# A change to a kernel

A Trainium2 kernel in raw Bass. Each change is traced through the code before it is run; then its result is given, and at the end why.

## The inputs

From the reference program:

~~~python
kernel_name = 'mk_gnn_preln_d2_gnn_r8_b9e438'
~~~

The reference program's inputs, by name, type and shape:

~~~text
x: float32 [6250, 128]
src: int32 [200000]
dst: int32 [200000]
edge_attr_64: float32 [200000, 64]
L0_gnn_W: float32 [128, 128]
L0_gnn_att: float32 [1, 4, 64]
L0_gnn_bias: float32 [128]
L1_gnn_W1: float32 [320, 256]
L1_gnn_b1: float32 [256]
L1_gnn_W2: float32 [256, 128]
L1_gnn_b2: float32 [128]
~~~

## The kernel

This version passes the check below. Parts that the changes do not touch are left out, as marked.

~~~python
from contextlib import ExitStack
import concourse.bass as bass
from concourse import mybir
F32 = mybir.dt.float32
BF16 = mybir.dt.bfloat16
I32 = mybir.dt.int32
F16 = mybir.dt.float16
ALU = mybir.AluOpType
ACT = mybir.ActivationFunctionType
X = mybir.AxisListType.X
P = 128
NODES, EDGES = 6250, 200000
D, HEADS, OC, ED, HID = 128, 4, 32, 64, 256
NB = -(-NODES // P)
NODES_P = NB * P
# ... lines 16 to 19 left out
BLK = P // 2
NBK = NODES_P // BLK
# ... lines 22 to 27 left out
F_SD, F_LOW, F_DLOW, F_DHIGH, F_IDX, REC = ED, ED + 4, ED + 5, ED + 6, ED + 7, ED + 8
FILL = 26
HF = HEADS + 1
HALF_ROW = 32
HG = G // 2
LK = HF * NB
# ... lines 34 to 54 left out
def freed(eng, sem, k, per=1):
    if not first(k, 2):
        eng.wait_ge(sem, (k - 1) * per)
class Chain:
    def __init__(self, eng, sem):
        self.eng, self.sem, self.n = eng, sem, 0
    def __call__(self, ins):
        self.n += 1
        ins.then_inc(self.sem, 1)
        self.eng.wait_ge(self.sem, self.n)
def row(ap, *dims):
    return ap.unsqueeze(1).to_broadcast(list(dims))
def col(ap, *dims):
    return ap.unsqueeze(len(dims) - 1).to_broadcast(list(dims))
def build(nc, x, src, dst, src_t, dst_t, ea, W, att, bias, W1, b1, W2, b2, out):
    dram = lambda name, shape, dt: nc.dram_tensor(name, shape, dt).ap()
# ... lines 71 to 75 left out
    h_d = dram("h_d", (NODES_P, D), F32)
    x2_d = dram("x2_d", (NODES_P, D), F32)
    q_d = dram("q_d", (NODES_P, HID), F32)
    src_v, dst_v = (a.rearrange("(p g j) -> p g j", p=P, j=G) for a in (src, dst))
    ea_v = ea.rearrange("(g p j) f -> g p j f", p=P, j=G)
    with ExitStack() as top:
        def sb(name, shape, dt, ctx=top):
            return ctx.enter_context(nc.sbuf_tensor(name, shape, dt))
        def pb(name, ctx, dt=F32):
            return ctx.enter_context(nc.psum_tensor(name, [P, 2048 // (4 if dt == F32 else 2)], dt))
        def sem(name):
            return top.enter_context(nc.semaphore(name))
# ... lines 88 to 105 left out
        with ExitStack() as edges:
# ... lines 107 to 118 left out
            with ExitStack() as ctx:
                FOUR = 4
                xs = sb("xs", [P, NB, D], F32, ctx)
                cent = sb("cent", [P, NB, D], F32, ctx)
                st = sb("st", [P, 4, NB], F32, ctx)
                hb = sb("hb", [P, D], F32, ctx)
                hT = sb("hT", [P, P], F32, ctx)
                hrow = sb("hrow", [P, D], F32, ctx)
                wx = sb("wx", [P, D + 2 * HEADS], F32, ctx)
# ... lines 128 to 145 left out
                s_in, s_int, s_iota = sem("inputs"), sem("ints_loaded"), sem("iota_ready")
# ... lines 147 to 157 left out
                def _(sp):
                    sp.dma_start(src_i[:, :, :], src_v).then_inc(s_int, 16)
                    sp.dma_start(xs[:, :, :], x.rearrange("(b p) d -> p b d", p=P)).then_inc(s_in, 16)
# ... lines 161 to 215 left out
                def _(v):
                    link = Chain(v, s_c)
# ... lines 218 to 223 left out
                    v.tensor_scalar(upper[:, :], part[:, 0:1], float(BLK), None, ALU.is_ge)
                    v.tensor_scalar(upper_col[:, :], iota[:, :], float(BLK), None, ALU.is_ge)
                    v.tensor_scalar(ident_b[:, :], iota[:, :], part[:, 0:1], None, ALU.is_equal)
                    v.tensor_scalar(not_below[:, :, :], row(iota[:, :], P, HG, P), part[:, 0:1], -3.0, ALU.is_ge, ALU.mult)
# ... lines 228 to 236 left out
                    v.tensor_scalar(in_half[:, :], upper[:, :], -float(BLK), part[:, 0:1], ALU.mult, ALU.add)
# ... lines 238 to 242 left out
                    v.tensor_scalar(mask[:, NB:LK].rearrange("p (h a) -> p h a", h=HEADS), row(pick[:, :], P, HEADS, NB),
# ... lines 244 to 258 left out
                    for s in range(2):
                        v.tensor_tensor(wa[:, s, :, :], wx[:, 0:D].rearrange("p (h c) -> p h c", h=HEADS),
                                        attb[:, :, s, :], ALU.mult)
                    link(v.memset(head[:, :, :], 0.0))
                    v.tensor_reduce(wx[:, D:D + 2 * HEADS], wa[:, :, :, :].rearrange("p s h c -> p (s h) c"),
                                    X, ALU.add).then_inc(s_wx, 1)
                    v.wait_ge(s_in, 16)
                    link(v.tensor_reduce(st[:, 0, :], xs[:, :, :], X, ALU.add))
                    link(v.tensor_scalar(st[:, 1, :], st[:, 0, :], 1.0 / D, None, ALU.mult))
                    v.tensor_tensor(cent[:, :, :], xs[:, :, :], col(st[:, 1, :], P, NB, D), ALU.subtract).then_inc(s_cent, 1)
# ... lines 269 to 278 left out
                    v.tensor_scalar(st[:, 3, :], st[:, 2, :], 1.0 / D, EPS, ALU.mult, ALU.add).then_inc(s_var, 1)
                    def onehot(g, par):
                        freed(v, s_hist, g)
                        tile = lambda a: a[:, bass.ds(g, 1), :].rearrange("p o j -> p (o j)")
                        v.tensor_tensor(oh_low[:, par, :, :], row(tile(low_src), P, P, G), iota_g[:, :, :], ALU.is_equal)
                        v.tensor_tensor(oh_high[:, par, :, :], col(tile(high_src), P, G, NB), row(iota_b[:, 0:NB], P, G, NB),
# ... lines 285 to 293 left out
                def _(pe):
                    def count(g, par, begin):
# ... lines 296 to 298 left out
                        for j in range(G):
                            mm = pe.matmul(hist[par][:, j * NB:G * NB], oh_low[:, par, :, j],
                                           row(oh_high[:, par, j, :], P, G - j, NB), start=(j == 0), stop=(j == G - 1),
                                           skip_group_check=True)
                        mm.then_inc(s_hist, 1)
                    def step(it):
# ... lines 305 to 307 left out
                        pe.transpose(tp[:, 0:P], hb[:, :], ident[:, :]).then_inc(s_t, 1)
# ... lines 309 to 313 left out
                        pe.matmul(mp[:, 0:D + 2 * HEADS], hT[:, :], wx[:, :], start=True, stop=True).then_inc(s_mm, 1)
# ... lines 315 to 321 left out
                def _(act):
                    act.dma_start(flat_i[:, 0, :], src_t.rearrange("(p c) -> p c", p=P)).then_inc(s_flat, 16)
                    act.dma_start(wx[:, 0:D], W).then_inc(s_attl, 16)
# ... lines 325 to 328 left out
                    def digit_rows(k):
                        act.wait_ge(s_fb, k + 1)
                        for r in range(3):
                            ins = act.activation(rows[:, 3 * k + r, :], bits[:, 2 + r, :], ACT.Copy)
                        ins.then_inc(s_row, 1)
                    meta_of = lambda f: meta[:, :, :, f].rearrange("p g j -> p (g j)")
                    act.wait_ge(s_sb, 1)
                    act.activation(meta_of(0), bits[:, 0, :], ACT.Copy)
# ... lines 337 to 340 left out
                    act.activation(meta_of(1), bits[:, 5, :], ACT.Copy)
                    act.activation(meta_of(2), bits[:, 6, :], ACT.Copy)
# ... lines 343 to 346 left out
                    def moved(it, k):
# ... lines 348 to 352 left out
                        act.activation(pre[:, k, :], hist[k % 2][:, 0:G * NB], ACT.Copy).then_inc(s_pre, 1)
                    def normed(it):
                        act.activation(hb[:, :], cent[:, bass.ds(it, 1), :].rearrange("p o d -> p (o d)"), ACT.Relu,
                                       scale=st[:, 1, bass.ds(it, 1)]).then_inc(s_h, 1)
                    def step(it, last=False):
# ... lines 358 to 361 left out
                        act.activation(hT[:, :], tp[:, 0:P], ACT.Copy).then_inc(s_hT, 1)
# ... lines 363 to 369 left out
                        act.activation(hrow[:, :], mp[:, 0:D], ACT.Copy)
                        act.activation(head[:, bass.ds(it, 1), 0:HEADS].rearrange("p o h -> p (o h)"), mp[:, D:D + HEADS], ACT.Copy)
                        act.activation(tab_sd[:, :, bass.ds(it, 1)].rearrange("p h o -> p (h o)"),
                                       mp[:, D + HEADS:D + 2 * HEADS], ACT.Copy).then_inc(s_ev, 1)
# ... lines 374 to 379 left out
            with ExitStack() as ctx:
                NBANK, DEEP = G // 2, 4
# ... lines 382 to 426 left out
                def _(act):
# ... lines 428 to 434 left out
                    def group(g, at, last=False):
                        if not first(g, DEEP):
                            act.wait_ge(s_sc[at], (g - at) * (4 * G))
                        act.dma_start(rec[:, at, :, 0:ED], ea_v[bass.ds(g, 1), :, :, :].rearrange("o p j f -> (o p) j f")
# ... lines 439 to 470 left out
                def _(v):
                    link = Chain(v, s_b)
# ... lines 473 to 497 left out
                    def table(g, par):
                        if not first(g):
                            v.wait_ge(s_tab, g)
                        v.tensor_tensor(tab[:, par, :, :], pre[:, par, :].rearrange("p (j a) -> p j a", j=G),
                                        row(tab[:, 1 - par, G - 1, :], P, G, NB), ALU.add).then_inc(s_tab, 1)
# ... lines 503 to 546 left out
                def _(pe):
                    def matched(g, par, k):
# ... lines 549 to 552 left out
                        for j in range(HG):
                            of = hx[0:R_DST, par, (k * HG + j) * P:(k * HG + j + 1) * P]
                            mm = pe.matmul(rk[k][:, j * P:(j + 1) * P], of, of, start=False, stop=True, skip_group_check=True)
                        mm.then_inc(s_rk, 1)
                    def looked(g, par, b):
                        if not first(g):
                            pe.wait_ge(s_red, (g - 1) * NBANK + (b + 1))
                        for k in range(2):
                            j = 2 * b + k
                            slots = slice(j * P, (j + 1) * P)
# ... lines 563 to 566 left out
                            mm = pe.matmul(to[:, NB:LK], low[:, par, 1, slots], tab_sd[:, :, :].rearrange("p h a -> p (h a)"),
                                           start=False, stop=True, skip_group_check=True)
                        mm.then_inc(s_lk, 1)
# ... lines 570 to 585 left out
        S = TILES
        pw = sb("pw", [P, NBK, HID], F32)
        agg = sb("agg", [P, NB, HID], F32)
        pw_flat = pw[:, :, :].rearrange("p b f -> p (b f)")
# ... lines 590 to 594 left out
        with ExitStack() as soft:
            with ExitStack() as ctx:
                CH = 4
# ... lines 598 to 614 left out
                s_in = [sem(f"fields_loaded{k}") for k in range(CH)]
# ... lines 616 to 624 left out
                def _(sp):
                    for k in range(CH):
                        sp.dma_start(fld[:, k * SC:(k + 1) * SC, :], recs[:, k * SC:(k + 1) * SC, F_SD:F_IDX]).then_inc(s_in[k], 16)
# ... lines 628 to 637 left out
                def _(pe):
                    def turned(k, both):
                        pe.wait_ge(s_endr, k + 1)
                        mm = pe.transpose(tps[0][0:HEADS, 0:P], ends[:, 0, :], ident[:, :])
                        if both:
                            mm = pe.transpose(tps[1][0:HEADS, 0:P], ends[:, 1, :], ident[:, :])
                        mm.then_inc(s_endt, 1)
                    def back(k, both):
                        pe.wait_ge(s_carr, k + 1)
                        mm = pe.transpose(tps[2][:, 0:HEADS], carT[:, 0, 0:P], ident[0:HEADS, 0:HEADS])
                        if both:
                            mm = pe.transpose(tps[2][:, HEADS:2 * HEADS], carT[:, 1, 1:P + 1], ident[0:HEADS, 0:HEADS])
                        mm.then_inc(s_cart, 1)
                    pe.wait_ge(s_ge, 1)
                    for k in range(4):
                        mm = pe.matmul(bp[k][0:HALF_ROW + 1, 0:part4], ones[0:NBK, 0:HALF_ROW + 1],
                                       rest[0:NBK, k * part4:(k + 1) * part4], start=True, stop=True)
                    mm.then_inc(s_bp, 1)
# ... lines 656 to 660 left out
                def _(act):
                    act.wait_ge(s_heads, 16 * NB)
                    act.dma_start(hd[:, :, :], head_d[0:SLOTS, :].rearrange("(p c) f -> p c f", p=P)).then_inc(s_hd, 16)
                    for k in range(CH):
                        act.wait_ge(s_in[k], 16)
                        at = slice(k * SC, (k + 1) * SC)
                        act.activation(low_dst[:, at], fld[:, at, DLOW], ACT.Copy)
                        act.activation(high_dst[:, at], fld[:, at, DHIGH], ACT.Copy).then_inc(s_ld, 1)
# ... lines 669 to 680 left out
                def _(v):
                    link = Chain(v, s_ch)
# ... lines 683 to 689 left out
                    for k in range(4):
                        ins = v.tensor_scalar(blk[:, k * part4:(k + 1) * part4], bp[k][0:HALF_ROW + 1, 0:part4], float(NBK - 1),
                                              None, ALU.min)
                    link(ins)
# ... lines 694 to 701 left out
                    for h in range(HEADS):
                        ins = v.tensor_tensor_scan(al[:, h, :], fwd[:, 0:S], hd[:, :, h], 0.0, ALU.mult, ALU.add)
                    link(ins)
# ... lines 705 to 712 left out
                    def exchange(k, op, both):
                        v.wait_ge(s_endt, k + 2)
                        for s in range(1 + both):
                            ins = v.tensor_copy(endsT[:, s, :], tps[s][0:HEADS, 0:P])
                        link(ins)
                        ins = v.tensor_tensor_scan(carT[:, 0, 1:P + 1], flagT[:, 0, 0:P], endsT[:, 0, :], 0.0, ALU.mult, op)
                        if both:
                            link(v.tensor_tensor_scan(carT[:, 1, 0:P][:, ::-1], flagT[:, 2, 0:P][:, ::-1], endsT[:, 1, ::-1], 0.0,
                                                      ALU.mult, op))
                            ins = v.tensor_tensor(carT[:, 1, 0:P], carT[:, 1, 0:P], flagT[:, 1, 0:P], ALU.mult)
                        ins.then_inc(s_carr, 1)
                    def carried(k, outs, op, both):
                        v.wait_ge(s_cart, k + 1)
                        link(v.tensor_copy(car[:, 0:1 + both, :].rearrange("p s h -> p (s h)"), tps[2][:, 0:(1 + both) * HEADS]))
                        for o, h in zip(outs, range(HEADS)):
                            ins = v.scalar_tensor_tensor(out=o, in0=from_first[:, :], scalar=car[:, 0, h:h + 1], in1=o,
                                                         op0=ALU.mult, op1=op)
                        link(ins)
# ... lines 731 to 742 left out
                    for k in range(CH):
                        v.wait_ge(s_in[k], 16)
                        at = slice(k * SC, (k + 1) * SC)
                        for h in range(HEADS):
                            ins = v.tensor_tensor(al[:, h, at], al[:, h, at], fld[:, at, h], ALU.add)
                        link(ins)
                        link(v.scalar_tensor_tensor(out=al[:, :, at], in0=al[:, :, at], scalar=SLOPE, in1=al[:, :, at],
                                                    op0=ALU.mult, op1=ALU.max))
                        for h in range(HEADS):
                            ins = v.tensor_tensor_scan(hd[:, at, h], no_head[:, at], al[:, h, at],
                                                       hd[:, k * SC - 1:k * SC, h] if k else 0.0, ALU.mult, ALU.max)
                        link(ins)
                    def spread():
                        for h in range(HEADS):
                            ins = v.tensor_tensor_scan(sc[:, h, ::-1], next_no_head[:, ::-1], hd[:, ::-1, h], 0.0, ALU.mult, ALU.max)
                        link(ins)
# ... lines 759 to 763 left out
                    link(v.tensor_scalar(low_out[:, :], low_in[:, :], BLK - 1, None, ALU.bitwise_and))
                    carried(1, [sc[:, h, :] for h in range(HEADS)], ALU.max, True)
                    for h in range(HEADS):
                        link(later(h, sc[:, h, :], ALU.max))
                        v.tensor_tensor(al[:, h, :], al[:, h, :], sc[:, h, :], ALU.subtract).then_inc(s_mr, 1)
                    v.tensor_copy(lowrow[:, :], low_out[:, :]).then_inc(s_lr, 1)
                    for h in range(HEADS):
                        v.wait_ge(s_exp, h + 1)
                        link(v.tensor_tensor(sc[:, h, :], sc[:, h, :], rest[:, :], ALU.mult))
                        link(v.tensor_tensor(sc[:, h, :], sc[:, h, :], al[:, h, :], ALU.add))
                        ins = v.tensor_tensor_scan(hd[:, :, h], no_head, sc[:, h, :], 0.0, ALU.mult, ALU.add)
                    link(ins)
                    spread()
                    exchange(2, ALU.add, True)
                    carried(2, [sc[:, h, :] for h in range(HEADS)], ALU.add, True)
                    for h in range(HEADS):
                        later(h, sc[:, h, :], ALU.add).then_inc(s_dn, 1)
                    v.wait_ge(s_ld, CH)
                    for h in range(HEADS):
                        v.wait_ge(s_r0, h + 1)
                        v.wait_ge(s_dn, h + 1)
                        link(v.tensor_tensor(line[HEADS], sc[:, h, :], line[h], ALU.mult))
                        link(v.scalar_tensor_tensor(out=sc[:, h, :], in0=line[HEADS], scalar=2.0, in1=line[h],
# ... lines 787 to 792 stand in the diff
            ENDS = [sum(SIZES[:c + 1]) for c in range(len(SIZES))]
            NC = len(SIZES)
            starts = [e - n for n, e in zip(SIZES, ENDS)]
            chunk = [slice(b, e) for b, e in zip(starts, ENDS)]
            ea_in = sb("g_ea", [P, 2, G, ED], F32, ctx)
            aux = sb("g_aux", [P, 2, G, REC - F_LOW], F32, ctx)
            lrow = sb("g_lrow", [P, 2, GE], BF16, ctx)
            mix = sb("g_mix", [P, 2, G, P], F32, ctx)
            oh = sb("g_oh", [P, 2, G, P], F32, ctx)
            qg = sb("g_q", [P, 2, G, HID], F32, ctx)
            hid = sb("g_hid", [P, PG, 2, HID], F32, ctx)
            minus = sb("g_minus", [P, 2, G], F32, ctx)
            one_col = sb("g_one", [P, 1], F32, ctx)
            tp = [pb(f"g_tp{k}", ctx) for k in range(2)]
# ... lines 807 to 813 stand in the diff
            oh_high = carve(pw_flat, (2 * HEADS + 2) * S + 4 * GE, 4 * G * NB).rearrange("p (k j a) -> p k j a", k=4, j=G)
            x2 = carve(agg_flat, 0, NB * D).rearrange("p (b d) -> p b d", d=D)
            hh = carve(agg_flat, NB * D, NB * D).rearrange("p (b d) -> p b d", d=D)
# ... lines 817 to 826 stand in the diff
            d_dist, d_lo = sem("e_distances_ready"), sem("e_low_ready")
            s_x, s_hh, s_par, s_xb0 = sem("x_loaded"), sem("h_loaded"), sem("l1_weights_loaded"), sem("x_biased")
# ... lines 829 to 836 stand in the diff
            s_tp, s_eaT, s_hp, s_pre = sem("g_turned"), sem("g_eaT_ready"), sem("g_product"), sem("g_pre_ready")
            s_hid, s_ap, s_agg = sem("g_hidden_ready"), sem("g_pair_summed"), sem("g_added")
            s_const, s_dist, s_neg = sem("g_constants"), sem("g_distances_ready"), sem("g_minus_ready")
            s_go2, s_tb, s_lb = sem("gather_begun"), sem("g_turn_begun"), sem("g_load_begun")
            block = ctx.enter_context(nc.Block())
            @block.sync
            def _(sp):
                def load(g, par):
                    one = bass.ds(g, 1)
                    recs = rec_d.rearrange("(g j p) f -> g p j f", p=P, j=G)[one, :, :, :].rearrange("o p j f -> (o p) j f")
                    if not first(g, 2):
                        sp.wait_ge(s_tp, g - 1)
                    sp.dma_start(ea_in[:, par, :, :], recs[:, :, 0:ED]).then_inc(s_ld[par], 16)
                    if not first(g, 2):
                        sp.wait_ge(s_dist, (g - 1) * 2)
                    sp.dma_start(lrow[ED:P, par, :], low_row_d.rearrange("(g e) -> g e", e=GE)[one, :]
                                 .to_broadcast([BLK, GE])).then_inc(s_lr[par], 16)
                    if not first(g, 2):
                        for u in range(PG):
                            sp.wait_ge(s_q[par][u], (g - par) * 16)
                        sp.sem_inc(s_lb, 1)
                        sp.wait_ge(s_oh, (g - 1) * 2)
                    sp.dma_start(aux[:, par, :, :], recs[:, :, F_LOW:REC]).then_inc(s_ix[par], 16)
                sp.dma_start(x2[:, :, :], x.rearrange("(b p) d -> p b d", p=P)).then_inc(s_x, 16)
                sp.dma_start(bias_b[:, :], bias.rearrange("(o f) -> o f", o=1).to_broadcast([P, D])).then_inc(s_par, 16)
                sp.dma_start(hh[:, :, :], h_d.rearrange("(b p) d -> p b d", p=P)).then_inc(s_hh, 16)
# ... lines 863 to 873 stand in the diff
            @block.gpsimd
# ... lines 875 to 884 stand in the diff
                    pool.sem_inc(s_go2, 1)
                    for j in range(G):
                        if j % 2 == 0 and not first(g, 2):
                            pool.wait_ge(s_hid, (g - 2) * PG + (j // 2 + 1))
                            pool.sem_inc(s_go2, 1)
                        pool.indirect_dma_start(qg[:, par, j, :], None, q_d,
                                                bass.IndirectOffsetOnAxis(ap=aux[:, par, j, F_IDX - F_LOW:REC - F_LOW].bitcast(I32), axis=0)
                                                ).then_inc(s_q[par][j // 2], 16)
                pairs(pool, gather, NGS)
            @block.vector
            def _(v):
                def weigh(g, at):
                    tile = lambda a: a[:, bass.ds(g * G, G)]
                    if not first(g, 4):
                        v.wait_ge(d_acc, g - 3)
                    v.tensor_tensor(oh_high[:, at, :, :], col(tile(high_dst), P, G, NB), row(iota[:, 0:NB], P, G, NB),
                                    ALU.is_equal).then_inc(d_hi, 1)
                    v.tensor_tensor(oh_low[:, at, 0:HG, :], col(low_dst[:, bass.ds(g * G, HG)], P, HG, P),
                                    row(iota[:, :], P, HG, P), ALU.is_equal)
                    v.wait_ge(d_hi, g + 1)
                    v.tensor_tensor(oh_w[:, at, :, :, :], oh_high[:, at, :, :].unsqueeze(2).to_broadcast([P, G, HEADS, NB]),
# ... lines 906 to 917 stand in the diff
                        by_head = hh[:, bs, :].rearrange("p b (h c) -> p b h c", h=HEADS)
# ... lines 919 to 924 stand in the diff
                        link(v.tensor_scalar(st[:, 1, bs], st[:, 0, bs], 1.0 / D, None, ALU.mult))
                    elif step == 3:
                        v.tensor_tensor(hh[:, bs, :], x2[:, bs, :], col(st[:, 1, bs], P, n, D), ALU.subtract).then_inc(s_cent, 1)
                    elif step == 4:
                        v.wait_ge(s_sq, c + 1)
                        link(v.tensor_reduce(st[:, 2, bs], sq[:, 0:n, :], X, ALU.add))
                        v.tensor_scalar(st[:, 3, bs], st[:, 2, bs], 1.0 / D, EPS, ALU.mult, ALU.add).then_inc(s_var, 1)
                    else:
                        v.wait_ge(s_std, c + 1)
                        v.reciprocal(st[:, 1, bs], st[:, 0, bs]).then_inc(s_rstd, 1)
                for step in range(6):
                    normalise(0, step)
                for c in range(NC):
                    for i in range(SIZES[c]):
                        b = chunk[c].start + i
                        v.scalar_tensor_tensor(out=x2[:, b, :], in0=b2_b[:, :], scalar=deg[:, b:b + 1], in1=x2[:, b, :],
                                               op0=ALU.mult, op1=ALU.add).then_inc(s_xb, 1)
# ... lines 942 to 950 stand in the diff
                    ins.then_inc(s_oh, 1)
                def add(g, par, u):
                    v.wait_ge(s_q[par][u], (g - par) * 16 + 32)
                    v.wait_ge(s_hp, g * PG + (u + 1))
                    v.tensor_tensor(qg[:, par, 2 * u:2 * u + 2, :], hp[u][:, :].rearrange("p (k f) -> p k f", k=2),
                                    qg[:, par, 2 * u:2 * u + 2, :], ALU.add).then_inc(s_pre, 1)
                def node_block(g, j):
                    return v.value_load(blk[HALF_ROW:HALF_ROW + 1, bass.ds(g * G + j, 1)], min_val=0, max_val=NB - 1)
                def collect(g, j, b):
                    v.wait_ge(s_ap, g * PG + (j // 2 + 1))
                    if not (first(g) and j == 0):
                        v.wait_ge(s_agg, g * G + j)
                    to = agg[:, bass.ds(b, 1), :].rearrange("p o f -> p (o f)")
                    v.tensor_tensor(to, to, ap[j // 2 % 2][:, j % 2 * HID:(j % 2 + 1) * HID], ALU.add).then_inc(s_agg, 1)
                def group(g, par, last=False):
                    for u in range(PG):
                        add(g, par, u)
                        sums = [(g, j) if j >= 0 else (g - 1, G + j) for j in (2 * u - 5, 2 * u - 4) if j >= 0 or not first(g)]
                        bs = [node_block(*at) for at in sums]
                        if len(sums) == 2:
                            collect(*sums[0], bs[0])
                        if not last and u >= 2:
# ... lines 973 to 975 left out
                        if sums:
                            collect(*sums[-1], bs[-1])
# ... lines 978 to 982 left out
                v.wait_ge(s_xs, 16 * NC)
# ... lines 984 to 995 left out
            def _(act):
                def turned_low(g, at):
                    if not first(g, 4):
                        act.wait_ge(d_acc, g - 3)
                    for j in range(HG, G):
                        ins = act.activation(oh_low[:, at, j, :], iota[:, :], ACT.Abs, bias=low_dst[:, bass.ds(g * G + j, 1)], scale=-1.0)
                    ins.then_inc(d_dist, 1)
# ... lines 1003 to 1006 left out
                act.wait_ge(d_acc, NGS)
                act.dma_start(pw[0:ED, :, :], W1[2 * D:2 * D + ED, :].unsqueeze(1).to_broadcast([ED, NBK, HID])).then_inc(s_pw, 16)
                def square(c):
                    act.wait_ge(s_cent, c + 1)
                    if c:
                        act.wait_ge(s_var, c)
                    act.activation(sq[:, 0:SIZES[c], :], hh[:, chunk[c], :], ACT.Square).then_inc(s_sq, 1)
                def root(c):
                    act.wait_ge(s_var, c + 1)
                    act.activation(st[:, 0, chunk[c]], st[:, 3, chunk[c]], ACT.Sqrt).then_inc(s_std, 1)
                def normed(b):
                    if b in starts:
                        act.wait_ge(s_rstd, starts.index(b) + 1)
                    if b >= 2:
                        act.wait_ge(s_t, b - 1)
                    act.activation(hb[:, b % 2, :], hh[:, b, :], ACT.Relu, scale=st[:, 1, b:b + 1]).then_inc(s_h, 1)
                square(0)
                root(0)
                normed(0)
                normed(1)
                for c in range(NC):
                    for i in range(SIZES[c]):
# ... lines 1029 to 1035 stand in the diff
                        if c + 1 < NC and 4 * (SIZES[c] - 3) // 5 + 1 == i:
# ... lines 1037 to 1046 stand in the diff
                                          x2[:, chunk[c - 1], :]).then_inc(s_xs, 16)
                act.wait_ge(s_xb, NB)
                act.dma_start(x2_d[chunk[NC - 1].start * P:NB * P, :].rearrange("(b p) d -> p b d", p=P),
                              x2[:, chunk[NC - 1], :]).then_inc(s_xs, 16)
                def turned(g, par, k):
                    act.wait_ge(s_tp, g + 1)
                    if k == 0 and not first(g, 2):
                        act.wait_ge(s_hp, (g - 1) * PG)
                    act.activation(mix[0:ED, par, k:G:2, :], tp[par][k * ED:(k + 1) * ED, :].rearrange("p (j e) -> p j e", j=PG),
                                   ACT.Copy).then_inc(s_eaT, 1)
                def distance(g, par, half):
                    if half == 0:
                        act.wait_ge(s_lr[par], (g - par) * 8 + 16)
                    cols = slice(half * HG * P, (half + 1) * HG * P)
                    act.activation(mix[ED:P, par, half * HG:(half + 1) * HG, :].rearrange("p j q -> p (j q)"),
                                   lrow[ED:P, par, cols], ACT.Abs, bias=minus[ED:P, 0, 0:1]).then_inc(s_dist, 1)
                def turned_onehot(g, par, half):
                    act.wait_ge(s_dist, g * 2 + (half + 1))
                    at = mix[ED:P, par, half * HG:(half + 1) * HG, :].rearrange("p j q -> p (j q)")
                    act.activation(at, at, ACT.Relu, bias=one_col[ED:P, 0:1], scale=-1.0).then_inc(s_ohT, 1)
                def group(g, par, last=False):
                    for u in range(PG):
# ... lines 1069 to 1085 left out
                act.wait_ge(s_xs, 16 * NC)
                act.activation(agg[:, NB // 2:NB, :].rearrange("p b (s d) -> p (b s) d", d=P),
                               row(ones[:, :], P, 2 * (NB - NB // 2), P), ACT.Copy, scale=0.0).then_inc(s_az, 1)
# ... lines 1089 to 1093 left out
                group(NGS - 2, 0)
                group(NGS - 1, 1, last=True)
            @block.tensor
            def _(pe):
                def weighted(g, at):
                    pe.wait_ge(d_w, g + 1)
                    for j in range(G):
                        if j == HG:
                            pe.wait_ge(d_lo, g + 1)
                        mm = pe.matmul(acc[:, 0:HEADS * NB], oh_low[:, at, j, :],
                                       oh_w[:, at, j, :, :].rearrange("p h a -> p (h a)"),
                                       start=first(g) and j == 0, stop=isinstance(g, int) and g == NGS - 1 and j == G - 1,
                                       skip_group_check=True)
                    mm.then_inc(d_acc, 1)
                quads(pe, weighted, NGS)
                pe.wait_ge(s_par, 64)
                def turn_block(b):
                    if b >= 2:
                        pe.wait_ge(s_hT, b - 1)
                    pe.wait_ge(s_h, b + 1)
                    pe.transpose(tp[b % 2][:, 0:P], hb[:, b % 2, :], ident[:, :]).then_inc(s_t, 1)
                turn_block(0)
# ... lines 1116 to 1131 stand in the diff
                        pe.wait_ge(s_eaT, g * 2 - 2)
                    pe.sem_inc(s_tb, 1)
                    for u in range(PG):
                        mm = pe.transpose(tp[par][:, u * P:(u + 1) * P], ea_in[:, par, 2 * u:2 * u + 2, :].rearrange("p j f -> p (j f)"),
                                          ident[:, :])
                    mm.then_inc(s_tp, 1)
                def blocks_of(g, u):
                    return [pe.value_load(blk[0:1, bass.ds(g * G + 2 * u + k, 1)], min_val=0, max_val=NBK - 1) for k in range(2)]
                def hidden(g, par, u, b):
                    if u % 2 == 0:
                        pe.wait_ge(s_ohT, g * 2 + (u // 2 + 1))
                        if u == 0:
                            pe.wait_ge(s_eaT, g * 2 + 2)
                    if not first(g):
                        pe.wait_ge(s_pre, (g - 1) * PG + (u + 1))
                    for k in range(2):
                        mm = pe.matmul(hp[u][:, k * HID:(k + 1) * HID], mix[:, par, 2 * u + k, :],
                                       pw[:, bass.ds(b[k], 1), :].rearrange("p o f -> p (o f)"), start=True, stop=True)
                    mm.then_inc(s_hp, 1)
                def summed(g, par, u, begin=False):
                    if u % 2 == 0:
                        pe.wait_ge(s_oh, g * 2 + (u // 2 + 1))
# ... lines 1154 to 1156 left out
                    for k in range(2):
                        mm = pe.matmul(ap[u % 2][:, k * HID:(k + 1) * HID], oh[:, par, 2 * u + k, :], hid[:, u, k, :],
                                       start=True, stop=True)
                    mm.then_inc(s_ap, 1)
                def group(g, par, last=False):
                    for u in range(PG):
                        if u == PG - 1:
                            summed(g, par, 0, begin=first(g))
                        elif not first(g):
                            summed(g - 1, 1 - par, u + 1, begin=first(g - 1))
                        hidden(g, par, u, blocks_of(g, u))
                        if u == 0 and not last:
                            turn(g + 1, 1 - par)
                turn(0, 0)
                pe.wait_ge(s_wg, 1)
                pe.wait_ge(s_qm, NB)
                pe.wait_ge(s_pm, NB)
                pe.wait_ge(s_pw, 16)
                group(0, 0)
                group(1, 1)
                with pe.Fori(1, NGS // 2 - 1) as i:
                    group(i * 2, 0)
                    group(i * 2 + 1, 1)
                group(NGS - 2, 0)
                group(NGS - 1, 1, last=True)
                for u in range(1, PG):
                    summed(NGS - 1, 1, u)
# ... lines 1184 to 1211 stand in the diff
            def _(act):
                for b in range(NB):
                    act.wait_ge(s_t, b + 1)
                    if b >= DEEP:
                        act.wait_ge(s_op, b - DEEP + 1)
                    act.activation(aT[:, b % DEEP, :, :].rearrange("p s n -> p (s n)"), tp[b % DEEP][:, 0:2 * P], ACT.Copy
                                   ).then_inc(s_aT, 1)
            @block.tensor
            def _(pe):
                def turn(b):
                    if b >= DEEP:
                        pe.wait_ge(s_aT, b - DEEP + 1)
                    pe.sem_inc(s_tb, 1)
                    for s in range(2):
# ... lines 1226 to 1232 stand in the diff
                    if b >= 4:
                        pe.wait_ge(s_x, b - 3)
                    pe.wait_ge(s_aT, b + 1)
                    for s in range(2):
                        mm = pe.matmul(op[b % 4][:, 0:D], aT[:, b % DEEP, s, :], w2[:, s, :], start=(s == 0), stop=(s == 1))
                    mm.then_inc(s_op, 1)
def kernel(x, src, dst, edge_attr_64, L0_gnn_W, L0_gnn_att, L0_gnn_bias, L1_gnn_W1, L1_gnn_b1, L1_gnn_W2, L1_gnn_b2):
    import numpy as np
    import concourse.bacc as bacc
    from concourse.bass_utils import run_bass_kernel_spmd
    def padded(a, n, fill):
        a = np.asarray(a)
        return np.concatenate([a, np.full((n - a.shape[0],) + a.shape[1:], fill, a.dtype)])
    def turned(a):
        return a.reshape(NG, P, G).transpose(0, 2, 1).reshape(-1)
    def by_partition(a):
        return a.reshape(NG, P, G).transpose(1, 0, 2).reshape(-1)
    src_p, dst_p = padded(src, EDGES_P, NODES_P), padded(dst, EDGES_P, NODES_P)
    arrays = {
        "x": padded(x, NODES_P, 0), "src": by_partition(src_p), "dst": by_partition(dst_p), "src_t": turned(src_p), "dst_t": turned(dst_p),
        "ea": padded(edge_attr_64, EDGES_P, 0), "W": L0_gnn_W, "att": L0_gnn_att, "bias": L0_gnn_bias,
        "W1": L1_gnn_W1, "b1": L1_gnn_b1, "W2": L1_gnn_W2, "b2": L1_gnn_b2,
# ... lines 1255 to 1258 left out
    out = nc.dram_tensor("out", (NODES, D), F32, kind="ExternalOutput").ap()
# ... lines 1260 to 1262 left out
~~~

## The check

Each version is built for the chip and then run in the instruction-level simulator with its race detector on. The run must end, and the outputs must be finite and agree with the reference within bounds. A version can fail by a data race, a semaphore race, a deadlock, NaN or inf, wrong values, a read of memory that it has not written, or a refusal by the build. The simulator fills memory that was never written with NaN and refuses most reads of bytes that still belong to an earlier tile.

## Change 1, to the kernel above

~~~diff
--- before.py
+++ after.py
@@ -787,6 +787,8 @@
                                                     op0=ALU.subtract, op1=ALU.mult))
                         link(v.scalar_tensor_tensor(out=al[:, h, :], in0=al[:, h, :], scalar=-1.0, in1=sc[:, h, :],
                                                     op0=ALU.mult, op1=ALU.mult))
+        w2 = sb("w2", [P, 2, D], F32)
+        s_w2 = sem("w2_loaded")
         with ExitStack() as ctx:
             PG = G // 2
             SIZES = (5, 8, 12, 12, 12)
@@ -807,7 +809,7 @@
             hp = [pb(f"g_hp{k}", ctx) for k in range(4)]
             ap = [pb(f"g_ap{k}", ctx) for k in range(2)]
             s_ld, s_lr, s_ix = ([sem(f"g_{n}_loaded{k}") for k in range(2)] for n in ("attributes", "rows", "index"))
-            acc, qp, pp = ap[0], hp[0:2], hp[2:4]
+            acc = ap[0]
             carve = lambda flat, at, n: flat[:, at:at + n]
             oh_w = carve(pw_flat, HEADS * S, 4 * G * HEADS * NB).rearrange("p (k j h a) -> p k j h a", k=4, j=G, h=HEADS)
             oh_low = carve(pw_flat, (2 * HEADS + 2) * S, 4 * GE).rearrange("p (k j q) -> p k j q", k=4, j=G)
@@ -817,10 +819,10 @@
             qg_flat = qg[:, :, :, :].rearrange("p k j f -> p (k j f)")
             hid_flat = hid[:, :, :, :].rearrange("p u k f -> p (u k f)")
             w1 = carve(qg_flat, 0, 2 * HID).rearrange("p (s f) -> p s f", s=2)
-            qrow = carve(qg_flat, 2 * HID, 2 * HID).rearrange("p (s f) -> p s f", s=2)
-            hb = carve(qg_flat, 4 * HID, 2 * D).rearrange("p (s d) -> p s d", s=2)
-            hT = carve(qg_flat, 5 * HID, 2 * P).rearrange("p (s d) -> p s d", s=2)
-            sq = carve(qg_flat, 6 * HID, max(SIZES) * D).rearrange("p (b d) -> p b d", d=D)
+            qrow = carve(qg_flat, 2 * HID, 4 * HID).rearrange("p (s f) -> p s f", s=4)
+            hb = carve(qg_flat, 6 * HID, 2 * D).rearrange("p (s d) -> p s d", s=2)
+            hT = carve(qg_flat, 7 * HID, 2 * P).rearrange("p (s d) -> p s d", s=2)
+            sq = carve(qg_flat, 8 * HID, max(SIZES) * D).rearrange("p (b d) -> p b d", d=D)
             bias_b, b1_b, b2_b = carve(hid_flat, 0, D), carve(hid_flat, D, HID), carve(hid_flat, D + HID, D)
             st = carve(hid_flat, 2 * HID, 4 * NB).rearrange("p (k b) -> p k b", k=4)
             d_hi, d_w, d_acc = sem("e_high_ready"), sem("e_weights_ready"), sem("e_multiplied")
@@ -829,8 +831,8 @@
             s_pw, s_wg, s_nc = sem("w1c_loaded"), sem("sums_moved"), sem("l1_norm_chain")
             s_cent, s_sq, s_var, s_std, s_rstd = (sem(f"l1_{k}") for k in ("centred", "squared", "var_ready", "std_ready", "rstd_ready"))
             s_h, s_t, s_hT = sem("l1_h_ready"), sem("l1_h_turned"), sem("l1_hT_ready")
-            s_qr, s_p, s_qm, s_pm = sem("l1_q_ready"), sem("l1_p_ready"), sem("l1_q_moved"), sem("l1_p_moved")
-            s_qs = [sem(f"q_stored{k}") for k in range(2)]
+            s_qp, s_qm, s_pm = sem("l1_products_ready"), sem("l1_q_moved"), sem("l1_p_moved")
+            s_qs = [sem(f"q_stored{k}") for k in range(4)]
             s_xb, s_xs = sem("x2_ready"), sem("x2_stored")
             s_q = [[sem(f"g_gathered{k}_{u}") for u in range(PG)] for k in range(2)]
             s_oh, s_ohT, s_az = sem("g_onehot_ready"), sem("g_onehotT_ready"), sem("agg_zeroed")
@@ -863,11 +865,12 @@
                 sp.dma_start(b1_b[:, :], b1.rearrange("(o f) -> o f", o=1).to_broadcast([P, HID])).then_inc(s_par, 16)
                 sp.dma_start(b2_b[:, :], b2.rearrange("(o f) -> o f", o=1).to_broadcast([P, D])).then_inc(s_par, 16)
                 sp.dma_start(w1[:, :, :], W1[0:2 * D, :].rearrange("(s d) f -> d s f", s=2)).then_inc(s_par, 16)
+                sp.dma_start(w2[:, :, :], W2.rearrange("(s p) d -> p s d", p=P)).then_inc(s_w2, 16)
                 load(0, 0)
                 load(1, 1)
                 for b in range(NB):
                     sp.wait_ge(s_qm, b + 1)
-                    sp.dma_start(q_d[b * P:(b + 1) * P, :], qrow[:, b % 2, :]).then_inc(s_qs[b % 2], 16)
+                    sp.dma_start(q_d[b * P:(b + 1) * P, :], qrow[:, b % 4, :]).then_inc(s_qs[b % 4], 16)
                 with sp.Fori(1, NGS // 2) as i:
                     load(i * 2, 0)
                     load(i * 2 + 1, 1)
@@ -875,10 +878,10 @@
             def _(pool):
                 pool.wait_ge(s_x, 16)
                 pool.wait_ge(s_par, 64)
-                for bs in chunk:
+                for bs in chunk[1:]:
                     pool.tensor_tensor(x2[:, bs, :], x2[:, bs, :], row(bias_b[:, :], P, bs.stop - bs.start, D), ALU.add).then_inc(s_xb0, 1)
-                pool.wait_ge(s_qs[0], 16 * (NB - NB // 2))
-                pool.wait_ge(s_qs[1], 16 * (NB // 2))
+                for k in range(4):
+                    pool.wait_ge(s_qs[k], 16 * len(range(k, NB, 4)))
                 pool.wait_ge(s_pm, NB)
                 def gather(g, par):
                     pool.wait_ge(s_ix[par], (g - par) * 8 + 16)
@@ -906,12 +909,14 @@
                                     al[:, :, bass.ds(g * G, G)].rearrange("p h j -> p j h")
                                     .unsqueeze(3).to_broadcast([P, G, HEADS, NB]), ALU.mult).then_inc(d_w, 1)
                 quads(v, weigh, NGS)
+                link = Chain(v, s_nc)
+                v.wait_ge(s_x, 16)
+                v.wait_ge(s_par, 64)
+                link(v.tensor_tensor(x2[:, chunk[0], :], x2[:, chunk[0], :], row(bias_b[:, :], P, SIZES[0], D), ALU.add))
                 v.wait_ge(d_acc, NGS)
                 v.tensor_copy(wgt[:, :, :].rearrange("p h a -> p (h a)"), acc[:, 0:HEADS * NB]).then_inc(s_wg, 1)
                 v.wait_ge(s_wg, 1)
                 v.wait_ge(s_hh, 16)
-                v.wait_ge(s_xb0, NC)
-                link = Chain(v, s_nc)
                 def normalise(c, step):
                     bs, n = chunk[c], SIZES[c]
                     if step == 0:
@@ -919,6 +924,8 @@
                         link(v.tensor_tensor(by_head, by_head, wgt[:, :, bs].rearrange("p h b -> p b h").unsqueeze(3)
                                              .to_broadcast([P, n, HEADS, OC]), ALU.mult))
                     elif step == 1:
+                        if c:
+                            v.wait_ge(s_xb0, c)
                         link(v.tensor_tensor(x2[:, bs, :], x2[:, bs, :], hh[:, bs, :], ALU.add))
                     elif step == 2:
                         link(v.tensor_reduce(st[:, 0, bs], x2[:, bs, :], X, ALU.add))
@@ -942,9 +949,11 @@
                         for step in range(6):
                             if c + 1 < NC and step * (SIZES[c] - 3) // 5 == i:
                                 normalise(c + 1, step)
-                        v.wait_ge(s_p, b + 1)
-                        v.tensor_tensor(pw[ED:P, 2 * b:2 * b + 2, :], pp[b % 2][ED:P, :].rearrange("p (s f) -> p s f", s=2),
-                                        row(b1_b[ED:P, :], BLK, 2, HID), ALU.add).then_inc(s_pm, 1)
+                        v.wait_ge(s_qp, b + 1)
+                        for k in range(2):
+                            at = slice(k * BLK, (k + 1) * BLK)
+                            ins = v.tensor_tensor(pw[ED:P, 2 * b + k, :], hp[b % 4][at, 0:HID], b1_b[at, :], ALU.add)
+                        ins.then_inc(s_pm, 1)
                 def onehot(g, par, half):
                     for j in range(half * HG, (half + 1) * HG):
                         ins = v.tensor_scalar(oh[:, par, j, :], iota[:, :], aux[:, par, j, 0:1], None, ALU.is_equal)
@@ -1029,7 +1038,7 @@
                         b = chunk[c].start + i
                         act.wait_ge(s_t, b + 1)
                         if b >= 2:
-                            act.wait_ge(s_p, b - 1)
+                            act.wait_ge(s_qp, b - 1)
                         act.activation(hT[:, b % 2, :], tp[b % 2][:, 0:P], ACT.Copy).then_inc(s_hT, 1)
                         if c + 1 < NC and 3 * (SIZES[c] - 3) // 5 + 1 == i:
                             square(c + 1)
@@ -1037,10 +1046,10 @@
                             root(c + 1)
                         if b + 2 < NB:
                             normed(b + 2)
-                        act.wait_ge(s_qr, b + 1)
-                        if b >= 2:
-                            act.wait_ge(s_qs[b % 2], b // 2 * 16)
-                        act.activation(qrow[:, b % 2, :], qp[b % 2][:, 0:HID], ACT.Copy).then_inc(s_qm, 1)
+                        act.wait_ge(s_qp, b + 1)
+                        if b >= 4:
+                            act.wait_ge(s_qs[b % 4], b // 4 * 16)
+                        act.activation(qrow[:, b % 4, :], hp[b % 4][:, HID:2 * HID], ACT.Copy).then_inc(s_qm, 1)
                         if c and i == 1:
                             act.wait_ge(s_xb, ENDS[c - 1])
                             act.dma_start(x2_d[chunk[c - 1].start * P:ENDS[c - 1] * P, :].rearrange("(b p) d -> p b d", p=P),
@@ -1116,16 +1125,12 @@
                 for b in range(NB):
                     if b + 1 < NB:
                         turn_block(b + 1)
-                    if b >= 2:
-                        pe.wait_ge(s_qm, b - 1)
+                    if b >= 4:
+                        pe.wait_ge(s_qm, b - 3)
+                        pe.wait_ge(s_pm, b - 3)
                     pe.wait_ge(s_hT, b + 1)
-                    pe.matmul(qp[b % 2][:, 0:HID], hT[:, b % 2, :], w1[:, 1, :], start=True, stop=True).then_inc(s_qr, 1)
-                    if b >= 2:
-                        pe.wait_ge(s_pm, b - 1)
-                    for k in range(2):
-                        mm = pe.matmul(pp[b % 2][ED:P, k * HID:(k + 1) * HID], hT[:, b % 2, k * BLK:(k + 1) * BLK], w1[:, 0, :],
-                                       start=True, stop=True)
-                    mm.then_inc(s_p, 1)
+                    pe.matmul(hp[b % 4][:, :], hT[:, b % 2, :], w1[:, :, :].rearrange("p s f -> p (s f)"), start=True, stop=True
+                              ).then_inc(s_qp, 1)
                 def turn(g, par):
                     pe.wait_ge(s_ld[par], (g - par) * 8 + 16)
                     if not first(g, 2):
@@ -1184,28 +1189,31 @@
         with ExitStack() as ctx:
             DEEP = 2
             x2 = sb("x2_out", [P, NB, D], F32, ctx)
-            w2 = sb("w2", [P, 2, D], F32, ctx)
             aT = sb("aT", [P, DEEP, 2, P], F32, ctx)
             tp = [pb(f"o_tp{k}", ctx) for k in range(DEEP)]
             op = [pb(f"o_op{k}", ctx) for k in range(4)]
-            s_in, s_op, s_x, s_o = sem("o_inputs"), sem("o_product"), sem("o_row_ready"), sem("o_stored")
+            parts, stores = (0, 4, 12, 24, 36, NB), (0, 18, 32, 41, 46, NODES // P)
+            s_in = [sem(f"o_rows_loaded{k}") for k in range(len(parts) - 1)]
+            s_op, s_x, s_o = sem("o_product"), sem("o_row_ready"), sem("o_stored")
             s_t, s_aT = sem("o_turned"), sem("o_aT_ready")
             block = ctx.enter_context(nc.Block())
-            full_b, half_b = NODES // P, NB // 2
+            full_b = NODES // P
             @block.sync
             def _(sp):
-                sp.dma_start(w2[:, :, :], W2.rearrange("(s p) d -> p s d", p=P)).then_inc(s_in, 16)
-                sp.dma_start(x2[:, :, :], x2_d.rearrange("(b p) d -> p b d", p=P)).then_inc(s_in, 16)
-                sp.wait_ge(s_x, half_b)
-                sp.dma_start(out[0:half_b * P, :].rearrange("(b p) d -> p b d", p=P), x2[:, 0:half_b, :]).then_inc(s_o, 16)
+                rows_of = lambda a, lo, hi: a[lo * P:hi * P, :].rearrange("(b p) d -> p b d", p=P)
+                for k in range(len(parts) - 1):
+                    sp.dma_start(x2[:, parts[k]:parts[k + 1], :], rows_of(x2_d, parts[k], parts[k + 1])).then_inc(s_in[k], 16)
+                for k in range(len(stores) - 1):
+                    sp.wait_ge(s_x, stores[k + 1])
+                    sp.dma_start(rows_of(out, stores[k], stores[k + 1]), x2[:, stores[k]:stores[k + 1], :]).then_inc(s_o, 16)
                 sp.wait_ge(s_x, NB)
-                sp.dma_start(out[half_b * P:full_b * P, :].rearrange("(b p) d -> p b d", p=P), x2[:, half_b:full_b, :]).then_inc(s_o, 16)
                 sp.dma_start(out[full_b * P:NODES, :], x2[0:NODES - full_b * P, full_b, :]).then_inc(s_o, 16)
-                sp.wait_ge(s_o, 48)
+                sp.wait_ge(s_o, 16 * len(stores))
             @block.vector
             def _(v):
-                v.wait_ge(s_in, 32)
                 for b in range(NB):
+                    if b in parts:
+                        v.wait_ge(s_in[parts.index(b)], 16)
                     v.wait_ge(s_op, b + 1)
                     v.tensor_tensor(x2[:, b, :], x2[:, b, :], op[b % 4][:, 0:D], ALU.add).then_inc(s_x, 1)
             @block.scalar
@@ -1226,7 +1234,7 @@
                         mm = pe.transpose(tp[b % DEEP][:, s * P:(s + 1) * P], agg[:, b, s * P:(s + 1) * P], ident[:, :])
                     mm.then_inc(s_t, 1)
                 turn(0)
-                pe.wait_ge(s_in, 32)
+                pe.wait_ge(s_w2, 16)
                 for b in range(NB):
                     if b + 1 < NB:
                         turn(b + 1)
~~~

### Trace

1. The diff, in order.
   - `w2` moves to the outer stack, with a new `s_w2`.
   - `qp`/`pp` go, and all four `hp` banks serve the node product.
   - `qrow` grows to 4 slots; `hb`, `hT` and `sq` shift inside `qg_flat`.
   - `s_qr`/`s_p` become `s_qp`, and `s_qs` has four members.
   - sync loads `w2` and stores from `qrow[:, b % 4, :]`.
   - gpsimd biases `chunk[1:]` only and waits on four `s_qs`.
   - vector biases chunk 0 and waits on `s_xb0` per chunk.
   - vector reads `hp[b % 4]` columns 0:256 and scalar reads columns 256:512.
   - PE issues one 512-column matmul per block.
   - The output block splits its loads and stores by `parts` and `stores`.

2. Do the carves fit? `PG` indexes four `hp` banks, so G = 8 and `qg` holds 2*8 = 16 units of HID per partition. `w1` takes 0-2, `qrow` 2-6, `hb` 6-7 and `hT` 7-8. `sq` starts at 8 and needs 12*128 = 1536 = 6 units, ending at 14. Nothing overlaps, and 14 < 16.

3. Space: `w2` adds 2*128*4 = 1024 bytes. pw 98*256*4 = 100352, agg 50176, g_ea 4096, g_aux 256, g_lrow 4096, mix 8192, oh 8192, qg 16384, hid 8192, minus and one 68. These give 200004, and `w2` makes 201028. `blk`, `iota`, `ident`, `ones`, `wgt` and `deg` add perhaps 8.8 KB. Their declarations, and those of any other persistent buffers, are left out. The Trainium skill's SBUF page gives about 208 KiB = 212992 usable. The printed part does not exceed it, but the total cannot be formed, so a small risk stays open.

4. Is the merged matmul the same arithmetic? Formerly `w1[:, 1, :]` gave q, and `w1[:, 0, :]` gave two 64-row halves, both placed at partitions 64:128. Now `w1` flattened as (s f) puts p in columns 0:256 and q in 256:512. Vector reads `hp[b % 4][at, 0:HID]` with `at` = 0:64, then 64:128, into `pw[ED:P, 2 * b + k, :]`. Row k*64+r is the same node as before. The output is 512 fp32 = 2048 bytes, exactly one bank, and the moving operand has 512 columns. Both are allowed.

5. Operands of the new add: for k = 0 the PSUM and SBUF inputs both start at partition 0 and the output at 64. Only one input is PSUM, and there is only one SBUF tensor input, so no quadrant mismatch between SBUF inputs arises. `b1_b` is loaded to all 128 partitions under `s_par`. Vector now waits `s_par` 64 itself, the total of the four DMAs bias, b1, b2 and w1.

6. Reuse of `hp`: b = 0..3 use fresh banks. b = 4 waits `s_qm` 1 and `s_pm` 1, which are block 0's two reads. b = 48 waits for 45 on each, covering block 44. `ins.then_inc(s_pm, 1)` sits on the second vector instruction of the in-order queue. `group(0, 0)` still follows `s_qm` and `s_pm` at NB.

7. Reuse of `hT`: scalar at b = 2 waits `s_qp` 1, so matmul 0 has finished reading slot 0. At b = 48 it waits 47, matmul 46. For `qrow`, b = 4 waits `s_qs[0]` 16 and b = 48 waits 192, twelve stores of 0,4..44. A store on each semaphore is issued only after the former one is consumed. gpsimd's totals are 13, 12, 12 and 12 times 16. Gathers over these carves also wait `s_pm` NB, which follows every matmul and every `sq` read.

8. Can the deeper run-ahead lock up? In chunk 0, vector step 4 falls at i = 1 and waits `s_sq` 2, which scalar gives at i = 2. Scalar gets there through `s_t` 3 and `s_qp` 1..2, and PE needs no `s_pm` before b = 4. `root(1)` is at i = 2 and needs `s_var` from vector i = 1. Step 5 at i = 2 then sees `s_std`. In chunk 1, step 4 is at i = 4 and scalar's square is at i = 4. In size-12 chunks square is at 6 and step 4 at 7, root at 8 and step 5 at 9. Each wait has an earlier supplier.

9. Bias: gpsimd's increments 1..4 belong to chunks 1..4, and `normalise(c, 1)` waits for c before touching `x2[:, bs, :]`. Chunk 0 is added by vector with `link`, after `s_x` 16. Chain `s_nc` starts at zero once and is not re-created. The old `s_xb0` wait also carried `s_x` and `s_par`, and both are now waited directly.

10. Does anything share a bank across engines? After `s_qp` b+1, vector reads columns 0:256 of `hp[b % 4]` and scalar reads columns 256:512 of the same bank, in the same quadrants, and nothing orders the two. The Trainium skill's PSUM page says ScalarE-read with VectorE-read on one bank and quadrant raises a collision, disjoint columns included. The old code kept these reads in `qp` and `pp`, separate banks. As bytes, the reads are disjoint and neither writes, so an ordinary race test has no conflict. Whether the checker counts two reads as a bank conflict is not settled by the printed lines.

11. How much overlap is there? Both engines start on the same increment, though scalar may first do `square`, `root` or `normed`. Over 49 blocks some overlap is likely. A checker with read-read bank rules would thus fire.

12. Output block: b = 0, 4, 12, 24, 36 wait `s_in[0..4]`, each a single DMA. Stores end at 18, 32, 41, 46 and 48, each after the matching `s_x`. The tail of 106 rows waits for 49. Six stores give 96 = `16 * len(stores)`. `w2` is written in the previous block under `s_w2`, and PE waits 16 before the first use.

13. Weighed: all counts, carves and values close. The riskiest new access is the paired read of `hp[b % 4]`. `s_qm` and `s_pm` b-3 close it against PE's writes, but nothing closes read against read. Since neither access writes, passing is the more likely forecast, with a bank conflict as the main alternative and space far behind.

Verdict before the run: it passes the check (chance of passing: 66 in 100).

### Result

The version failed with a data race.

~~~text
PsumBankConflict: PSUM bank conflict (core 0): DVE READ(g_hp0) and the earlier Activation READ(g_hp0) both use PSUM bank 2, partitions 0-31, and nothing orders them: the earlier instruction is Activation instruction #2510 and engine DVE is only synchronized with Activation instructions through #2508.
Prior Instruction I-4666 : ACT Activation wait:S[l1_products_ready]>=1 out=[dt.float32@g_q_set+512:[[4096, 128], [1, 256]]] in=[dt.float32@g_hp0_set+256:[[512, 128], [1, 256]], 0, 1, 0] func=ActivationFunctionType.Copy  update:S[l1_q_moved]++1
Current Instruction I-3017 : DVE TensorTensor wait:S[l1_products_ready]>=1 out=[dt.float32@pw_set+1605632:[[25088, 64], [1, 256]]] in=[dt.float32@g_hp0_set:[[512, 64], [1, 256]], dt.float32@g_hid_set+128:[[2048, 64], [1, 256]]] op=AluOpType.add 
~~~

## Trying a fix

Step 10 found this fault. The DVE TensorTensor and the Activation Copy both wait only `l1_products_ready` >= 1 and read `g_hp0`, bank 2, partitions 0-31. A repair can order the two reads; `s_qm` already marks scalar's read, so vector can wait for it.

~~~diff
--- before.py
+++ after.py
@@ -951,4 +951,5 @@
                                 normalise(c + 1, step)
                         v.wait_ge(s_qp, b + 1)
+                        v.wait_ge(s_qm, b + 1)
                         for k in range(2):
                             at = slice(k * BLK, (k + 1) * BLK)
~~~

Vector reads `hp[b % 4]` only after scalar's copy of block b; the next copy from that bank follows PE's `s_pm` wait. The new risk is a cycle. Scalar's `square`, `root` and `normed` need vector steps from earlier iterations, placed before the new wait, and PE needs `s_pm` only four blocks back, so no cycle closes. No space changes. A second hidden fault, perhaps in the output block, is the remaining risk. Chance of passing: 88 in 100.

The patched version passed the check.

The run confirms that vector's wait for `s_qm` at b + 1 removes the conflict and closes no cycle; the patched version was not run on a chip. This cures the fault: in one bank the two reads need one order. It gives up their overlap, and from b = 4 vector also waits behind scalar's `s_qs` wait. Separate banks for the halves would keep the overlap but split the merged matmul. Change 1's other hunks passed only together.

## Why change 1 failed

The deciding rule is in the message and in the Trainium skill's PSUM page: two engines on the same bank and 32-partition quadrant collide, reads against reads and disjoint columns included. Before the change, `acc, qp, pp = ap[0], hp[0:2], hp[2:4]` kept the two reads in separate banks. On a chip, overlapping reads raise `PSUM_COLLISION` and can return wrong data, so a chip would be harmed whenever they overlap in time.

The trace in hindsight. Step 10 found the exact pair and cited the rule, then said "Whether the checker counts two reads as a bank conflict is not settled by the printed lines". The run settles it: bank and quadrant are the unit, reads included.

Step 13 then went wrong: "Since neither access writes, passing is the more likely forecast" applies the byte-race rule to a bank rule.

Step 11 weighed likely overlap in time, but the message objects to missing order. The patched version supplies that order with a semaphore the code already had.

Step 3's sum of 201028 recounts correctly; the passing build closes the risk that it left open. The other deciding counts hold: `sq` ending at 14 units, the supply of `s_sq`, the 13, 12, 12 and 12 stores, and 96 for `s_o`.

To carry over. When a change merges two PSUM results into one bank, list every engine that reads it. Two engines that access one bank and quadrant need an order between them, even with disjoint columns and no write.
